# Layer-normed selective state-space block, gated by a feed-forward branch, plus residual

A Trainium2 kernel in raw Bass, and a series of changes to it. Each change is traced through the code, then its result is given.

Each of four trips of a hardware loop processes one batch of 512 tokens: layer norm, input projection with a four-tap convolution, a selective scan in 32 units, a feed-forward branch in 11 tiles run between the scan units, gating, output projection and the residual add. The sync engine loads weights and inputs, the tensor engine multiplies and transposes into eight PSUM tensors, and the scalar, vector and gpsimd engines share the elementwise work. The buffer `S` is reused through views (`xt`, `acc_r`, `tmp_r`, `ssm`, `sg_r`, `xres`, `o_r`) of which those that share storage are live one after another within a batch. Order between engines comes from counting semaphores, whose wait values inside the loop grow with the batch index; in this kernel `yg_done` and `og_done` are each raised once by a memset before the loop, so their waits carry a `1 +`.

## The reference

~~~python
import numpy as np
import jax
import jax.numpy as jnp
def _softmax(x, axis=-1):
    return jax.nn.softmax(x, axis=axis)
def _gelu(x):
    return jax.nn.gelu(x, approximate=True)
def _silu(x):
    return jax.nn.silu(x)
def _sigmoid(x):
    return jax.nn.sigmoid(x)
def _layernorm(x, axis=-1, eps=1e-05):
    m = jnp.mean(x, axis=axis, keepdims=True)
    v = jnp.var(x, axis=axis, keepdims=True)
    return (x - m) / jnp.sqrt(v + eps)
def _scatter_add(tgt, idx, src, axis=0):
    return tgt.at[idx].add(src)
def _segment_sum(src, seg, n):
    return jax.ops.segment_sum(src, seg, n)
kernel_name = 'mk_recurrent_d1_jaxref_r8_84aeb4'
def setup_inputs(seed: int=0):
    np.random.seed(seed)
    _w = jnp.asarray
    def _L0_attn_setup():
        import jax, jax.numpy as jnp
        import numpy as np
        H = 512
        D = 1024
        N = 16
        K = 4
        R = 32
        BATCH = 1
        L = 256
        EPS = 1e-06
        def _rmsnorm(x, w):
            return x * jax.lax.rsqrt(jnp.mean(x * x, axis=-1, keepdims=True) + EPS) * w
        key = jax.random.key(seed)
        ks = jax.random.split(key, 10)
        s = 0.02
        return {'hidden_states': jax.random.normal(ks[0], (BATCH, L, H), jnp.float32), 'W_in': jax.random.normal(ks[1], (2 * D, H), jnp.float32) * s, 'conv_w': jax.random.normal(ks[2], (D, K), jnp.float32) * s, 'conv_b': jax.random.normal(ks[3], (D,), jnp.float32) * s, 'Wx': jax.random.normal(ks[4], (R + 2 * N, D), jnp.float32) * s, 'dt_ln_w': jnp.ones((R,), jnp.float32), 'b_ln_w': jnp.ones((N,), jnp.float32), 'c_ln_w': jnp.ones((N,), jnp.float32), 'Wdt': jax.random.normal(ks[5], (D, R), jnp.float32) * s, 'dt_bias': jax.random.normal(ks[6], (D,), jnp.float32) * s, 'A': -jnp.exp(jax.random.normal(ks[7], (D, N), jnp.float32) * 0.5), 'D_param': jnp.ones((D,), jnp.float32), 'W_out': jax.random.normal(ks[8], (H, D), jnp.float32) * s}
    _L0_attn_in = _L0_attn_setup()
    def _L0_ffn_setup():
        import jax, jax.numpy as jnp
        import numpy as np
        HIDDEN = 512
        INTER = 1376
        key = jax.random.key(seed)
        k0, k1, k2, k3 = jax.random.split(key, 4)
        scale_h = 1.0 / np.sqrt(HIDDEN)
        scale_i = 1.0 / np.sqrt(INTER)
        return {'x': jax.random.normal(k0, (4, 32, HIDDEN), dtype=jnp.float32), 'w_gate': jax.random.normal(k1, (INTER, HIDDEN), dtype=jnp.float32) * scale_h, 'w_up': jax.random.normal(k2, (INTER, HIDDEN), dtype=jnp.float32) * scale_h, 'w_down': jax.random.normal(k3, (HIDDEN, INTER), dtype=jnp.float32) * scale_i}
    _L0_ffn_in = _L0_ffn_setup()
    _d = {'L0_attn_hidden_states': _L0_attn_in['hidden_states'], 'L0_attn_W_in': _L0_attn_in['W_in'], 'L0_attn_conv_w': _L0_attn_in['conv_w'], 'L0_attn_conv_b': _L0_attn_in['conv_b'], 'L0_attn_Wx': _L0_attn_in['Wx'], 'L0_attn_dt_ln_w': _L0_attn_in['dt_ln_w'], 'L0_attn_b_ln_w': _L0_attn_in['b_ln_w'], 'L0_attn_c_ln_w': _L0_attn_in['c_ln_w'], 'L0_attn_Wdt': _L0_attn_in['Wdt'], 'L0_attn_dt_bias': _L0_attn_in['dt_bias'], 'L0_attn_A': _L0_attn_in['A'], 'L0_attn_D_param': _L0_attn_in['D_param'], 'L0_attn_W_out': _L0_attn_in['W_out'], 'L0_ffn_w_gate': _L0_ffn_in['w_gate'], 'L0_ffn_w_up': _L0_ffn_in['w_up'], 'L0_ffn_w_down': _L0_ffn_in['w_down']}
    _x0 = _d['L0_attn_hidden_states']
    _d['L0_attn_hidden_states'] = jax.random.normal(jax.random.fold_in(jax.random.key(seed), 1), (4, 512, 512), dtype=_x0.dtype)
    del _x0
    return _d
def reference(L0_attn_hidden_states, L0_attn_W_in, L0_attn_conv_w, L0_attn_conv_b, L0_attn_Wx, L0_attn_dt_ln_w, L0_attn_b_ln_w, L0_attn_c_ln_w, L0_attn_Wdt, L0_attn_dt_bias, L0_attn_A, L0_attn_D_param, L0_attn_W_out, L0_ffn_w_gate, L0_ffn_w_up, L0_ffn_w_down):
    def _L0_attn_ref(hidden_states, W_in, conv_w, conv_b, Wx, dt_ln_w, b_ln_w, c_ln_w, Wdt, dt_bias, A, D_param, W_out):
        import jax, jax.numpy as jnp
        import numpy as np
        H = 512
        D = 1024
        N = 16
        K = 4
        R = 32
        BATCH = 1
        L = 256
        EPS = 1e-06
        def _rmsnorm(x, w):
            return x * jax.lax.rsqrt(jnp.mean(x * x, axis=-1, keepdims=True) + EPS) * w
        proj = hidden_states @ W_in.T
        u, gate = jnp.split(proj, 2, axis=-1)
        x = jnp.transpose(u, (0, 2, 1))
        x = jax.lax.conv_general_dilated(x, conv_w[:, None, :], window_strides=(1,), padding=[(K - 1, 0)], dimension_numbers=('NCH', 'OIH', 'NCH'), feature_group_count=D)
        u = jax.nn.silu(jnp.transpose(x, (0, 2, 1)) + conv_b)
        ssm_p = u @ Wx.T
        dt, Bm, Cm = jnp.split(ssm_p, [R, R + N], axis=-1)
        dt = _rmsnorm(dt, dt_ln_w)
        Bm = _rmsnorm(Bm, b_ln_w)
        Cm = _rmsnorm(Cm, c_ln_w)
        delta = jax.nn.softplus(dt @ Wdt.T + dt_bias)
        def step(state, xs):
            d_t, B_t, C_t, u_t = xs
            dA = jnp.exp(d_t[..., None] * A)
            state = dA * state + (d_t * u_t)[..., None] * B_t[:, None, :]
            y_t = jnp.einsum('bdn,bn->bd', state, C_t)
            return (state, y_t)
        init = jnp.zeros((hidden_states.shape[0], D, N), hidden_states.dtype)
        xs = (jnp.swapaxes(delta, 0, 1), jnp.swapaxes(Bm, 0, 1), jnp.swapaxes(Cm, 0, 1), jnp.swapaxes(u, 0, 1))
        _, ys = jax.lax.scan(step, init, xs)
        y = jnp.swapaxes(ys, 0, 1) + u * D_param
        y = y * jax.nn.silu(gate)
        return y @ W_out.T
    def _L0_ffn_ref(x, w_gate, w_up, w_down):
        import jax, jax.numpy as jnp
        import numpy as np
        HIDDEN = 512
        INTER = 1376
        gate = jax.nn.silu(jnp.einsum('bsh,ih->bsi', x, w_gate))
        up = jnp.einsum('bsh,ih->bsi', x, w_up)
        return jnp.einsum('bsi,hi->bsh', gate * up, w_down)
    x = L0_attn_hidden_states
    xn = _layernorm(x, axis=-1)
    s = _L0_attn_ref(xn, L0_attn_W_in, L0_attn_conv_w, L0_attn_conv_b, L0_attn_Wx, L0_attn_dt_ln_w, L0_attn_b_ln_w, L0_attn_c_ln_w, L0_attn_Wdt, L0_attn_dt_bias, L0_attn_A, L0_attn_D_param, L0_attn_W_out)
    g = _silu(_L0_ffn_ref(xn, L0_ffn_w_gate, L0_ffn_w_up, L0_ffn_w_down))
    x = x + s * g
    return x
_drawn_inputs = setup_inputs
def setup_inputs(seed=0):
    import zlib
    import numpy as np
    out = dict(_drawn_inputs(seed))
    spreads = {'L0_attn_dt_ln_w': (1.0, 0.2),
     'L0_attn_b_ln_w': (1.0, 0.2),
     'L0_attn_c_ln_w': (1.0, 0.2),
     'L0_attn_D_param': (1.0, 0.2)}
    factors = {}
    for name, (base, spread) in spreads.items():
        noise = np.random.default_rng([zlib.crc32(name.encode()), seed]).standard_normal(out[name].shape)
        drawn = base * np.exp(spread * noise) if base else spread * noise
        out[name] = jnp.asarray(drawn.astype(out[name].dtype))
    for name, factor in factors.items():
        out[name] = (out[name] * factor).astype(out[name].dtype)
    return out
~~~

## The kernel

This version passes the check below.

~~~python
import numpy as np
import concourse.bass as bass
from concourse import mybir
from concourse.alu_op_type import AluOpType as ALU
from contextlib import ExitStack
NB, T, H, D, N, R, KC, I = 4, 512, 512, 1024, 16, 32, 4, 1376
P = 128
KH, KD, KI, TC = H // P, D // P, -(-I // P), T // P
HF = 2
JH = KD // HF
JQ = 2
QH = JH // JQ
UNITS = N * HF
F = R + 2 * N
LN_EPS, RMS_EPS = 1e-5, 1e-6
WD_RING, B_RING, S_RING = 3, 4, 3
def build(nc, x, w_in, w_out, w_x, w_dt, conv_w, conv_b, dt_b, a_par, d_par, ln_w, w_gu, w_dn, ident_d, out):
    fp32 = mybir.dt.float32
    ACT = mybir.ActivationFunctionType
    AX = mybir.AxisListType
    ctx = ExitStack()
    with ctx:
        def sb(name, shape):
            return ctx.enter_context(nc.sbuf_tensor("sb_" + name, shape, fp32))
        def sem(name):
            return ctx.enter_context(nc.semaphore(name))
        wout = sb("wout", [P, KD, H])
        wx = sb("wx", [P, KD, F])
        wdt = sb("wdt", [R, D])
        cw = sb("cw", [P, KD, KC])
        cb = sb("cb", [P, KD])
        dtb = sb("dtb", [P, KD])
        apar = sb("apar", [P, KD, N])
        dpar = sb("dpar", [P, KD])
        lnw = sb("lnw", [P, F])
        ident = sb("ident", [P, P])
        half = sb("half", [P, 3 * TC])
        win = sb("win", [P, KH, D])
        wgu = sb("wgu", [P, 2, 2, KH, P])
        wdn = sb("wdn", [P, WD_RING, H])
        xnT = sb("xnT", [P, KH, T])
        u = sb("u", [P, KD, T])
        delta = sb("delta", [P, KD, T])
        v = sb("v", [P, KD, T])
        nrm = sb("nrm", [P, TC, F])
        dtB = sb("dtB", [R + N, T])
        bb = sb("bb", [P, B_RING, T])
        dA = sb("dA", [P, S_RING, JQ, T])
        dBu = sb("dBu", [P, S_RING, JQ, T])
        h = sb("h", [P, 2, JH, T])
        yT = sb("yT", [P, TC, D])
        gffn = sb("gffn", [P, TC, H])
        S = sb("S", [P, KI, T])
        stats = sb("stats", [P, TC, 6])
        mv = sb("mv", [P, 3, TC])
        rstd = sb("rstd", [P, 2, TC])
        ms = sb("ms", [P, 3, TC, 3])
        xt = S[:, 0:TC, :]
        acc_r = [S[:, 4 + r, :] for r in range(2)]
        tmp_r = [S[:, 6 + r, :] for r in range(2)]
        ssm = S[:, 10, 0:TC * F].rearrange("p (c f) -> p c f", f=F)
        sg_r = [S[:, r, :] for r in range(2)]
        xres = S[:, 4:4 + TC, :]
        o_r = [S[:, 8 + r, :] for r in range(2)]
        pj = [ctx.enter_context(nc.psum_tensor(f"pj{i}", [P, T], fp32)) for i in range(4)]
        hT = [ctx.enter_context(nc.psum_tensor(f"hT{i}", [P, T], fp32)) for i in range(TC)]
        b_dram = nc.dram_tensor("b_rows", [N, T], fp32, kind="Internal").ap()
        const_in = sem("const_in")
        init_done = sem("init_done")
        x_in = sem("x_in")
        win_in = sem("win_in")
        ln_stat = sem("ln_stat")
        ln_aggr = sem("ln_aggr")
        ln_var = sem("ln_var")
        ln_rstd = sem("ln_rstd")
        xn_done = sem("xn_done")
        xT_ps = sem("xT_ps")
        xT_done = sem("xT_done")
        u_ps = sem("u_ps")
        tap0_done = sem("tap0_done")
        tap_done = sem("tap_done")
        ue_done = sem("ue_done")
        ur_done = sem("ur_done")
        u_done = sem("u_done")
        ssm_ps = sem("ssm_ps")
        sq_done = sem("sq_done")
        ms_done = sem("ms_done")
        mse_done = sem("mse_done")
        rms_done = sem("rms_done")
        nm_done = sem("nm_done")
        nrm_done = sem("nrm_done")
        dtT_ps = sem("dtT_ps")
        dtT_done = sem("dtT_done")
        b_out = sem("b_out")
        b_in = [sem(f"b_in{r}") for r in range(B_RING)]
        z_ps = sem("z_ps")
        sp_done = sem("sp_done")
        lin_done = sem("lin_done")
        del_done = sem("del_done")
        v_done = sem("v_done")
        dA_done = sem("dA_done")
        dBu_done = sem("dBu_done")
        scan_done = sem("scan_done")
        hT_ps = sem("hT_ps")
        y_done = sem("y_done")
        wgu_in = [sem(f"wgu_in{r}") for r in range(2)]
        wdn_in = [sem(f"wdn_in{r}") for r in range(WD_RING)]
        fg_ps = sem("fg_ps")
        fu_ps = sem("fu_ps")
        fe_done = sem("fe_done")
        fr_done = sem("fr_done")
        fs_done = sem("fs_done")
        f_done = sem("f_done")
        dn_used = sem("dn_used")
        ge_done = sem("ge_done")
        gr_done = sem("gr_done")
        g_done = sem("g_done")
        gt_ps = sem("gt_ps")
        yb_ps = sem("yb_ps")
        gte_done = sem("gte_done")
        gtr_done = sem("gtr_done")
        sg_done = sem("sg_done")
        yu_done = sem("yu_done")
        yg_done = sem("yg_done")
        o_ps = sem("o_ps")
        og_done = sem("og_done")
        o_done = sem("o_done")
        xr_in = sem("xr_in")
        out_dma = [sem(f"out_dma{r}") for r in range(2)]
        consts = [(wout, w_out), (wx, w_x), (wdt, w_dt), (cw, conv_w), (cb, conv_b), (dtb, dt_b),
                  (apar, a_par), (dpar, d_par), (ident, ident_d)]
        N_CONST = 16 * (len(consts) + 1)
        def ffn_slots(i):
            first_down = 2 * KI
            if i < first_down:
                return i // 2, i % 2, []
            share = [first_down + (t * (UNITS - first_down)) // KI for t in range(KI)]
            return None, None, [t for t in range(KI) if share[t] == i]
        block = ctx.enter_context(nc.Block())
        @block.sync
        def _(sp):
            for dst, src in consts:
                sp.dma_start(dst[:], src).then_inc(const_in, 16)
            sp.dma_start(lnw[:, :], ln_w.partition_broadcast(P)).then_inc(const_in, 16)
            with sp.Fori(0, NB) as b:
                sp.wait_ge(yg_done, 1 + b * KD)
                sp.dma_start(xt, x[bass.ds(b, 1), :, :].rearrange("o (c p) h -> p (o c) h", p=P)).then_inc(x_in, 16)
                sp.dma_start(win[:, :, :], w_in[0]).then_inc(win_in, 16)
                for t in range(2):
                    sp.dma_start(wgu[:, t % 2], w_gu[t]).then_inc(wgu_in[t % 2], 16)
                for t in range(WD_RING):
                    sp.dma_start(wdn[:, t, :], w_dn[t]).then_inc(wdn_in[t], 16)
                sp.wait_ge(dtT_done, b + 1)
                sp.dma_start(b_dram, dtB[R:R + N, :]).then_inc(b_out, 16)
                sp.wait_ge(b_out, (b + 1) * 16)
                for n in range(B_RING):
                    sp.dma_start(bb[:, n, :], b_dram[n, :].partition_broadcast(P)).then_inc(b_in[n], 16)
                sp.wait_ge(u_ps, (b + 1) * KD)
                sp.dma_start(win[:, :, :], w_in[1]).then_inc(win_in, 16)
                for n in range(N):
                    if n + B_RING < N:
                        sp.wait_ge(dBu_done, b * UNITS * QH + (n + 1) * HF * QH)
                        m = n + B_RING
                        sp.dma_start(bb[:, m % B_RING, :], b_dram[m, :].partition_broadcast(P)).then_inc(b_in[m % B_RING], 16)
                    if n + 2 < KI:
                        sp.wait_ge(fu_ps, b * KI + n + 1)
                        sp.dma_start(wgu[:, n % 2], w_gu[n + 2]).then_inc(wgu_in[n % 2], 16)
                for t in range(WD_RING, KI):
                    sp.wait_ge(dn_used, b * KI + t - WD_RING + 1)
                    sp.dma_start(wdn[:, t % WD_RING, :], w_dn[t]).then_inc(wdn_in[t % WD_RING], 16)
                sp.wait_ge(dn_used, (b + 1) * KI)
                sp.dma_start(xres, x[bass.ds(b, 1), :, :].rearrange("o (c p) h -> p (o c) h", p=P)).then_inc(xr_in, 16)
        @block.scalar
        def _(act):
            nc.scalar.preload_act_table_set("natural_log_exp_and_others")
            act.wait_ge(const_in, N_CONST)
            act.wait_ge(init_done, 3)
            with act.Fori(0, NB) as b:
                for k in range(KH):
                    act.wait_ge(xT_ps, b * KH + k + 1)
                    nc.scalar.copy(xnT[:, k, :], pj[k][:, :]).then_inc(xT_done, 1)
                for j in range(KD + 1):
                    if j < KD:
                        act.wait_ge(u_ps, b * KD + j + 1)
                        if j >= 2:
                            act.wait_ge(u_done, b * KD + j - 1)
                        nc.scalar.activation(acc_r[j % 2], pj[j % 4][:, :], ACT.Identity, bias=cb[:, j:j + 1],
                                             scale=cw[:, j, KC - 1:KC]).then_inc(tap0_done, 1)
                    if j > 0:
                        i = j - 1
                        act.wait_ge(tap_done, (b * KD + i + 1) * (KC - 1))
                        nc.scalar.activation(tmp_r[i % 2], acc_r[i % 2], ACT.Exp, scale=-1.0).then_inc(ue_done, 1)
                        act.wait_ge(ue_done, b * 2 * KD + 2 * i + 1)
                        nc.scalar.activation(tmp_r[i % 2], tmp_r[i % 2], ACT.Identity, bias=1.0).then_inc(ue_done, 1)
                act.wait_ge(ssm_ps, b + 1)
                p_ssm = pj[0][:, 0:TC * F].rearrange("p (c f) -> p c f", f=F)
                nc.scalar.activation(nrm[:, :, :], p_ssm, ACT.Square).then_inc(sq_done, 1)
                nc.scalar.copy(ssm[:, :, :], p_ssm).then_inc(sq_done, 1)
                act.wait_ge(dtT_ps, b + 1)
                nc.scalar.copy(dtB[:, :], pj[1][0:R + N, :]).then_inc(dtT_done, 1)
                for j in range(KD):
                    act.wait_ge(z_ps, b * KD + j + 1)
                    if j >= 2:
                        act.wait_ge(del_done, b * KD + j - 1)
                    a = acc_r[j % 2]
                    k = b * 3 * KD + 3 * j
                    nc.scalar.activation(a, pj[j % 4][:, :], ACT.Abs, bias=dtb[:, j:j + 1]).then_inc(sp_done, 1)
                    act.wait_ge(sp_done, k + 1)
                    nc.scalar.activation(a, a, ACT.Exp, scale=-1.0).then_inc(sp_done, 1)
                    act.wait_ge(sp_done, k + 2)
                    nc.scalar.activation(a, a, ACT.Ln, bias=1.0).then_inc(sp_done, 1)
                def silu_den(dst, src, done, count):
                    nc.scalar.activation(dst, src, ACT.Exp, scale=-1.0).then_inc(done, 1)
                    act.wait_ge(done, count + 1)
                    nc.scalar.activation(dst, dst, ACT.Identity, bias=1.0).then_inc(done, 1)
                for i in range(UNITS):
                    n, hf = i // HF, i % HF
                    for q in range(QH):
                        s = i * QH + q
                        if i == 0:
                            act.wait_ge(del_done, b * KD + (q + 1) * JQ)
                        elif i == 1:
                            act.wait_ge(del_done, b * KD + JH + (q + 1) * JQ)
                        if s >= S_RING:
                            act.wait_ge(scan_done, b * UNITS * QH + s - S_RING + 1)
                        for e in range(JQ):
                            j = hf * JH + q * JQ + e
                            last = nc.scalar.activation(dA[:, s % S_RING, e, 1:T], delta[:, j, 1:T], ACT.Exp,
                                                        scale=apar[:, j, n:n + 1])
                        last.then_inc(dA_done, 1)
                    if i >= 2 and i % 2 == 0 and (i - 2) // 2 < KI:
                        t = (i - 2) // 2
                        act.wait_ge(fg_ps, b * KI + t + 1)
                        if t >= TC:
                            act.wait_ge(fs_done, b * KI + t - TC + 1)
                        silu_den(gffn[:, t % TC, :], pj[2 * t % 4][:, :], fe_done, b * 2 * KI + 2 * t)
                act.wait_ge(dn_used, (b + 1) * KI)
                for c in range(TC):
                    if c == 0:
                        act.wait_ge(fs_done, (b + 1) * KI)
                    silu_den(gffn[:, c, :], pj[c][:, :], ge_done, b * 2 * TC + 2 * c)
                for j in range(KD):
                    act.wait_ge(gt_ps, b * KD + j + 1)
                    if j >= 2:
                        act.wait_ge(yg_done, 1 + b * KD + j - 1)
                    silu_den(sg_r[j % 2], pj[j % 2][:, :], gte_done, b * 2 * KD + 2 * j)
                for c in range(TC):
                    act.wait_ge(o_done, b * TC + c + 1)
                    act.dma_start(out[bass.ds(b, 1), c * P:(c + 1) * P, :].rearrange("o p h -> p (o h)"),
                                  o_r[c % 2]).then_inc(out_dma[c % 2], 16)
                for r in range(2):
                    act.wait_ge(out_dma[r], (b + 1) * TC * 8)
        @block.gpsimd
        def _(pool):
            pool.wait_ge(init_done, 3)
            with pool.Fori(0, NB) as b:
                pool.wait_ge(ln_var, b + 1)
                nc.gpsimd.tensor_tensor(rstd[:, 1, :], rstd[:, 0, :], half[:, 0:TC], ALU.pow).then_inc(ln_rstd, 1)
                for j in range(KD):
                    pool.wait_ge(ur_done, b * KD + j + 1)
                    nc.gpsimd.tensor_tensor(u[:, j, :], acc_r[j % 2], tmp_r[j % 2], ALU.mult).then_inc(u_done, 1)
                pool.wait_ge(mse_done, (b + 1) * 2)
                nc.gpsimd.tensor_tensor(ms[:, 2].rearrange("p c g -> p (c g)"), ms[:, 1].rearrange("p c g -> p (c g)"),
                                        half[:, :], ALU.pow).then_inc(rms_done, 1)
                for j in range(KD):
                    pool.wait_ge(sp_done, b * 3 * KD + 3 * (j + 1))
                    pool.wait_ge(lin_done, b * KD + j + 1)
                    nc.gpsimd.tensor_tensor(delta[:, j, :], acc_r[j % 2], tmp_r[j % 2], ALU.add).then_inc(del_done, 1)
                    pool.wait_ge(del_done, b * KD + j + 1)
                    nc.gpsimd.tensor_tensor(v[:, j, :], delta[:, j, :], u[:, j, :], ALU.mult).then_inc(v_done, 1)
                pool.wait_ge(v_done, (b + 1) * KD)
                for i in range(UNITS):
                    n, hf = i // HF, i % HF
                    if hf == 0:
                        pool.wait_ge(b_in[n % B_RING], b * (N // B_RING) * 16 + (n // B_RING + 1) * 16)
                    for q in range(QH):
                        s = i * QH + q
                        j = hf * JH + q * JQ
                        if s >= S_RING:
                            pool.wait_ge(scan_done, b * UNITS * QH + s - S_RING + 1)
                        nc.gpsimd.tensor_tensor(dBu[:, s % S_RING, :, :], v[:, j:j + JQ, :],
                                                bb[:, n % B_RING, :].unsqueeze(1).to_broadcast([P, JQ, T]),
                                                ALU.mult).then_inc(dBu_done, 1)
                for j in range(KD):
                    pool.wait_ge(sg_done, b * KD + j + 1)
                    pool.wait_ge(yu_done, b * KD + j + 1)
                    nc.gpsimd.tensor_tensor(u[:, j, :], u[:, j, :], sg_r[j % 2], ALU.mult).then_inc(yg_done, 1)
                pool.wait_ge(xr_in, (b + 1) * 16)
                for c in range(TC):
                    pool.wait_ge(og_done, 1 + b * TC + c + 1)
                    nc.gpsimd.tensor_tensor(o_r[c % 2], o_r[c % 2], xres[:, c, :], ALU.add).then_inc(o_done, 1)
        @block.vector
        def _(dve):
            nc.vector.memset(half[:, :], -0.5).then_inc(init_done, 1)
            for e in range(JQ):
                nc.vector.memset(dA[:, :, e, 0:1], 0.0).then_inc(init_done, 1)
            nc.vector.memset(mv[:, 0, :], 0.0).then_inc(yg_done, 1)
            nc.vector.memset(mv[:, 1, :], 0.0).then_inc(og_done, 1)
            dve.wait_ge(const_in, N_CONST)
            with dve.Fori(0, NB) as b:
                dve.wait_ge(x_in, (b + 1) * 16)
                for c in range(TC):
                    nc.vector.bn_stats(stats[:, c, :], xt[:, c, :]).then_inc(ln_stat, 1)
                dve.wait_ge(ln_stat, (b + 1) * TC)
                nc.vector.tensor_tensor(mv[:, 0, :], stats[:, :, 1], stats[:, :, 4], ALU.add).then_inc(ln_aggr, 1)
                nc.vector.tensor_tensor(mv[:, 1, :], stats[:, :, 1], stats[:, :, 4], ALU.subtract).then_inc(ln_aggr, 1)
                nc.vector.tensor_tensor(mv[:, 2, :], stats[:, :, 2], stats[:, :, 5], ALU.add).then_inc(ln_aggr, 1)
                dve.wait_ge(ln_aggr, b * 6 + 3)
                nc.vector.tensor_scalar(mv[:, 0, :], mv[:, 0, :], 0.5, None, ALU.mult).then_inc(ln_aggr, 1)
                nc.vector.tensor_tensor(mv[:, 1, :], mv[:, 1, :], mv[:, 1, :], ALU.mult).then_inc(ln_aggr, 1)
                nc.vector.tensor_scalar(mv[:, 2, :], mv[:, 2, :], 1.0 / H, LN_EPS, ALU.mult, ALU.add).then_inc(ln_aggr, 1)
                dve.wait_ge(ln_aggr, b * 6 + 6)
                nc.vector.scalar_tensor_tensor(out=rstd[:, 0, :], in0=mv[:, 1, :], scalar=0.25, in1=mv[:, 2, :],
                                               op0=ALU.mult, op1=ALU.add).then_inc(ln_var, 1)
                dve.wait_ge(ln_rstd, b + 1)
                for c in range(TC):
                    nc.vector.tensor_scalar(xt[:, c, :], xt[:, c, :], mv[:, 0, c:c + 1], rstd[:, 1, c:c + 1],
                                            ALU.subtract, ALU.mult).then_inc(xn_done, 1)
                for j in range(KD):
                    dve.wait_ge(u_ps, b * KD + j + 1)
                    for k in range(1, KC):
                        if k == 1:
                            dve.wait_ge(tap0_done, b * KD + j + 1)
                        else:
                            dve.wait_ge(tap_done, (b * KD + j) * (KC - 1) + k - 1)
                        nc.vector.scalar_tensor_tensor(
                            out=acc_r[j % 2][:, k:T], in0=pj[j % 4][:, 0:T - k], scalar=cw[:, j, KC - 1 - k:KC - k],
                            in1=acc_r[j % 2][:, k:T], op0=ALU.mult, op1=ALU.add).then_inc(tap_done, 1)
                    dve.wait_ge(ue_done, b * 2 * KD + 2 * (j + 1))
                    nc.vector.reciprocal(tmp_r[j % 2], tmp_r[j % 2]).then_inc(ur_done, 1)
                dve.wait_ge(sq_done, (b + 1) * 2)
                nc.vector.tensor_reduce(ms[:, 0, :, 0:1], nrm[:, :, 0:R], AX.X, ALU.add).then_inc(ms_done, 1)
                nc.vector.tensor_reduce(ms[:, 0, :, 1:3], nrm[:, :, R:F].rearrange("p c (g n) -> p c g n", n=N),
                                        AX.X, ALU.add).then_inc(ms_done, 1)
                dve.wait_ge(ms_done, (b + 1) * 2)
                nc.vector.tensor_scalar(ms[:, 1, :, 0:1], ms[:, 0, :, 0:1], 1.0 / R, RMS_EPS, ALU.mult, ALU.add).then_inc(mse_done, 1)
                nc.vector.tensor_scalar(ms[:, 1, :, 1:3], ms[:, 0, :, 1:3], 1.0 / N, RMS_EPS, ALU.mult, ALU.add).then_inc(mse_done, 1)
                dve.wait_ge(rms_done, b + 1)
                nc.vector.tensor_tensor(nrm[:, :, 0:R], ssm[:, :, 0:R], ms[:, 2, :, 0:1].to_broadcast([P, TC, R]),
                                        ALU.mult).then_inc(nm_done, 1)
                nc.vector.tensor_tensor(nrm[:, :, R:F].rearrange("p c (g n) -> p c g n", n=N),
                                        ssm[:, :, R:F].rearrange("p c (g n) -> p c g n", n=N),
                                        ms[:, 2, :, 1:3].unsqueeze(3).to_broadcast([P, TC, 2, N]),
                                        ALU.mult).then_inc(nm_done, 1)
                dve.wait_ge(nm_done, (b + 1) * 2)
                nc.vector.tensor_tensor(nrm[:, :, :], nrm[:, :, :], lnw[:, :].unsqueeze(1).to_broadcast([P, TC, F]),
                                        ALU.mult).then_inc(nrm_done, 1)
                for j in range(KD):
                    dve.wait_ge(z_ps, b * KD + j + 1)
                    dve.wait_ge(sp_done, b * 3 * KD + 3 * j + 1)
                    if j >= 2:
                        dve.wait_ge(del_done, b * KD + j - 1)
                    nc.vector.tensor_scalar(tmp_r[j % 2], pj[j % 4][:, :], dtb[:, j:j + 1], 0.0,
                                            ALU.add, ALU.max).then_inc(lin_done, 1)
                def add_state(i, c):
                    n, hf = i // HF, i % HF
                    y = yT[:, c, hf * JH * P:(hf + 1) * JH * P]
                    cn = nrm[:, c, R + N + n:R + N + n + 1]
                    dve.wait_ge(hT_ps, b * UNITS * TC + i * TC + c + 1)
                    if n == 0:
                        nc.vector.tensor_scalar(y, hT[c][:, :], cn, None, ALU.mult).then_inc(y_done, 1)
                    else:
                        dve.wait_ge(y_done, b * UNITS * TC + (i - HF) * TC + c + 1)
                        nc.vector.scalar_tensor_tensor(out=y, in0=hT[c][:, :], scalar=cn, in1=y,
                                                       op0=ALU.mult, op1=ALU.add).then_inc(y_done, 1)
                def ffn_tile(t):
                    g, up = pj[2 * t % 4], pj[(2 * t + 1) % 4]
                    dve.wait_ge(fe_done, b * 2 * KI + 2 * (t + 1))
                    nc.vector.reciprocal(gffn[:, t % TC, :], gffn[:, t % TC, :]).then_inc(fr_done, 1)
                    dve.wait_ge(fr_done, b * KI + t + 1)
                    nc.vector.tensor_tensor(S[:, t, :], g[:, :], gffn[:, t % TC, :], ALU.mult).then_inc(fs_done, 1)
                    dve.wait_ge(fu_ps, b * KI + t + 1)
                    dve.wait_ge(fs_done, b * KI + t + 1)
                    nc.vector.tensor_tensor(S[:, t, :], S[:, t, :], up[:, :], ALU.mult).then_inc(f_done, 1)
                for i in range(UNITS):
                    for q in range(QH):
                        s = i * QH + q
                        dve.wait_ge(dA_done, b * UNITS * QH + s + 1)
                        dve.wait_ge(dBu_done, b * UNITS * QH + s + 1)
                        if i >= 2 and q == 0:
                            dve.wait_ge(hT_ps, b * UNITS * TC + (i - 1) * TC)
                        nc.vector.tensor_tensor_scan(
                            h[:, i % 2, q * JQ:(q + 1) * JQ, :].rearrange("p j t -> p (j t)"),
                            dA[:, s % S_RING].rearrange("p j t -> p (j t)"),
                            dBu[:, s % S_RING].rearrange("p j t -> p (j t)"),
                            0.0, ALU.mult, ALU.add).then_inc(scan_done, 1)
                        if i > 0:
                            for c in range(q * TC // QH, (q + 1) * TC // QH):
                                add_state(i - 1, c)
                    if i >= 2 and i % 2 == 0 and (i - 2) // 2 < KI:
                        ffn_tile((i - 2) // 2)
                for c in range(TC):
                    add_state(UNITS - 1, c)
                for c in range(TC):
                    dve.wait_ge(ge_done, b * 2 * TC + 2 * (c + 1))
                    nc.vector.reciprocal(gffn[:, c, :], gffn[:, c, :]).then_inc(gr_done, 1)
                    dve.wait_ge(gr_done, b * TC + c + 1)
                    nc.vector.tensor_tensor(gffn[:, c, :], pj[c][:, :], gffn[:, c, :], ALU.mult).then_inc(g_done, 1)
                for j in range(KD):
                    dve.wait_ge(yb_ps, b * KD + j + 1)
                    nc.vector.scalar_tensor_tensor(out=u[:, j, :], in0=u[:, j, :], scalar=dpar[:, j:j + 1],
                                                   in1=pj[2 + j % 2][:, :], op0=ALU.mult, op1=ALU.add).then_inc(yu_done, 1)
                    dve.wait_ge(gte_done, b * 2 * KD + 2 * (j + 1))
                    nc.vector.reciprocal(sg_r[j % 2], sg_r[j % 2]).then_inc(gtr_done, 1)
                    dve.wait_ge(gtr_done, b * KD + j + 1)
                    nc.vector.tensor_tensor(sg_r[j % 2], pj[j % 2][:, :], sg_r[j % 2], ALU.mult).then_inc(sg_done, 1)
                for c in range(TC):
                    dve.wait_ge(o_ps, b * TC + c + 1)
                    if c >= 2:
                        dve.wait_ge(out_dma[c % 2], b * TC * 8 + c // 2 * 16)
                    nc.vector.tensor_tensor(o_r[c % 2], pj[c][:, :], gffn[:, c, :], ALU.mult).then_inc(og_done, 1)
        @block.tensor
        def _(pe):
            pe.wait_ge(const_in, N_CONST)
            with pe.Fori(0, NB) as b:
                pe.wait_ge(og_done, 1 + b * TC)
                for k in range(KH):
                    for c in range(TC):
                        if k == 0:
                            pe.wait_ge(xn_done, b * TC + c + 1)
                        last = nc.tensor.transpose(pj[k][:, c * P:(c + 1) * P], xt[:, c, k * P:(k + 1) * P], ident[:, :])
                    last.then_inc(xT_ps, 1)
                pe.wait_ge(xT_done, (b + 1) * KH)
                pe.wait_ge(win_in, b * 32 + 16)
                for j in range(KD):
                    if j >= 4:
                        pe.wait_ge(tap_done, (b * KD + j - 3) * (KC - 1))
                    for k in range(KH):
                        last = nc.tensor.matmul(pj[j % 4][:, :], win[:, k, j * P:(j + 1) * P], xnT[:, k, :],
                                                start=(k == 0), stop=(k == KH - 1))
                    last.then_inc(u_ps, 1)
                pe.wait_ge(u_done, (b + 1) * KD)
                for c in range(TC):
                    for j in range(KD):
                        last = nc.tensor.matmul(pj[0][:, c * F:(c + 1) * F], u[:, j, c * P:(c + 1) * P], wx[:, j, :],
                                                start=(j == 0), stop=(j == KD - 1))
                last.then_inc(ssm_ps, 1)
                pe.wait_ge(nrm_done, b + 1)
                for c in range(TC):
                    last = nc.tensor.matmul(pj[1][0:F, c * P:(c + 1) * P], nrm[:, c, :], ident[:, :], start=True, stop=True)
                last.then_inc(dtT_ps, 1)
                pe.wait_ge(dtT_done, b + 1)
                for j in range(KD):
                    if j >= 4:
                        pe.wait_ge(lin_done, b * KD + j - 3)
                    nc.tensor.matmul(pj[j % 4][:, :], wdt[:, j * P:(j + 1) * P], dtB[0:R, :],
                                     start=True, stop=True).then_inc(z_ps, 1)
                def ffn_part(t, part):
                    if part == 0:
                        pe.wait_ge(wgu_in[t % 2], b * 16 * ((KI + 1 - t % 2) // 2) + 16 * (t // 2 + 1))
                        if t < 2:
                            pe.wait_ge(lin_done, b * KD + 6 + 2 * t)
                        else:
                            pe.wait_ge(f_done, b * KI + t - 1)
                    for k in range(KH):
                        last = nc.tensor.matmul(pj[(2 * t + part) % 4][:, :], wgu[:, t % 2, part, k, :], xnT[:, k, :],
                                                start=(k == 0), stop=(k == KH - 1))
                    last.then_inc(fu_ps if part else fg_ps, 1)
                def ffn_down(t):
                    slot, turns = t % WD_RING, (KI + WD_RING - 1 - t % WD_RING) // WD_RING
                    pe.wait_ge(wdn_in[slot], b * 16 * turns + 16 * (t // WD_RING + 1))
                    pe.wait_ge(f_done, b * KI + (KI if t == 0 else t + 1))
                    for c in range(TC):
                        last = nc.tensor.matmul(pj[c][:, :], S[:, t, c * P:(c + 1) * P], wdn[:, slot, :],
                                                start=(t == 0), stop=(t == KI - 1))
                    last.then_inc(dn_used, 1)
                for i in range(UNITS):
                    pe.wait_ge(scan_done, b * UNITS * QH + (i + 1) * QH)
                    for c in range(TC):
                        if i > 0:
                            pe.wait_ge(y_done, b * UNITS * TC + (i - 1) * TC + c + 1)
                        for j in range(JH):
                            last = nc.tensor.transpose(hT[c][:, j * P:(j + 1) * P], h[:, i % 2, j, c * P:(c + 1) * P],
                                                       ident[:, :])
                        last.then_inc(hT_ps, 1)
                    t, part, downs = ffn_slots(i)
                    if t is not None:
                        ffn_part(t, part)
                    for t in downs:
                        ffn_down(t)
                pe.wait_ge(win_in, (b + 1) * 32)
                pe.wait_ge(y_done, (b + 1) * UNITS * TC)
                pe.wait_ge(g_done, (b + 1) * TC)
                for j in range(KD):
                    if j >= 2:
                        pe.wait_ge(sg_done, b * KD + j - 1)
                    for k in range(KH):
                        last = nc.tensor.matmul(pj[j % 2][:, :], win[:, k, j * P:(j + 1) * P], xnT[:, k, :],
                                                start=(k == 0), stop=(k == KH - 1))
                    last.then_inc(gt_ps, 1)
                    for c in range(TC):
                        last = nc.tensor.transpose(pj[2 + j % 2][:, c * P:(c + 1) * P], yT[:, c, j * P:(j + 1) * P],
                                                   ident[:, :])
                    last.then_inc(yb_ps, 1)
                pe.wait_ge(yg_done, 1 + (b + 1) * KD)
                for c in range(TC):
                    for j in range(KD):
                        last = nc.tensor.matmul(pj[c][:, :], u[:, j, c * P:(c + 1) * P], wout[:, j, :],
                                                start=(j == 0), stop=(j == KD - 1))
                    last.then_inc(o_ps, 1)
def kernel(**inputs):
    import concourse.bacc as bacc
    from concourse.bass_utils import run_bass_kernel_spmd
    def get(name):
        return np.asarray(inputs[name])
    def tiles(w):
        return np.ascontiguousarray(w.reshape(-1, P, w.shape[1]).transpose(1, 0, 2))
    def pad(w):
        return np.concatenate([w, np.zeros((KI * P - I, w.shape[1]), w.dtype)])
    w_in = get("L0_attn_W_in").T
    gate_up = [pad(get(f"L0_ffn_{n}")).T.reshape(KH, P, KI, P) for n in ("w_gate", "w_up")]
    arrays = {
        "x": get("L0_attn_hidden_states"),
        "w_in": np.stack([tiles(w_in[:, :D]), tiles(w_in[:, D:])]),
        "w_out": tiles(get("L0_attn_W_out").T),
        "w_x": tiles(get("L0_attn_Wx").T),
        "w_dt": get("L0_attn_Wdt").T,
        "conv_w": tiles(get("L0_attn_conv_w")),
        "conv_b": get("L0_attn_conv_b").reshape(KD, P).T,
        "dt_b": get("L0_attn_dt_bias").reshape(KD, P).T,
        "a_par": tiles(get("L0_attn_A")),
        "d_par": get("L0_attn_D_param").reshape(KD, P).T,
        "ln_w": np.concatenate([get("L0_attn_dt_ln_w"), get("L0_attn_b_ln_w"), get("L0_attn_c_ln_w")]),
        "w_gu": np.stack(gate_up).transpose(3, 2, 0, 1, 4),
        "w_dn": pad(get("L0_ffn_w_down").T).reshape(KI, P, H),
        "ident": np.eye(P, dtype=np.float32),
    }
    nc = bacc.Bacc("TRN2", target_bir_lowering=False, num_devices=1)
    args = []
    for name in arrays:
        arrays[name] = np.ascontiguousarray(arrays[name])
        args.append(nc.dram_tensor(name, arrays[name].shape, mybir.dt.float32, kind="ExternalInput").ap())
    out = nc.dram_tensor("out", (NB, T, H), mybir.dt.float32, kind="ExternalOutput").ap()
    build(nc, *args, out)
    r = run_bass_kernel_spmd(nc, [arrays], core_ids=[0])
    return r.results[0]["out"]
~~~

## The check

Each version is built for the chip and then run in the instruction-level simulator with its race detector on. The run must end, and the outputs must be finite and agree with the reference within bounds. A version can fail by a data race (a PSUM bank conflict among them), a semaphore race, a deadlock, NaN or inf, wrong values, a read of memory that it has not written, or a refusal by the build. The simulator fills memory that was never written with NaN and refuses most reads of bytes that still belong to an earlier tile.

## Change 1, to the kernel above

~~~diff
--- before.py
+++ after.py
@@ -143,9 +143,11 @@
                 sp.dma_start(dst[:], src).then_inc(const_in, 16)
             sp.dma_start(lnw[:, :], ln_w.partition_broadcast(P)).then_inc(const_in, 16)
             with sp.Fori(0, NB) as b:
-                sp.wait_ge(yg_done, 1 + b * KD)
+                sp.wait_ge(yg_done, b * KD)
+                sp.wait_ge(sg_done, b * KD)
                 sp.dma_start(xt, x[bass.ds(b, 1), :, :].rearrange("o (c p) h -> p (o c) h", p=P)).then_inc(x_in, 16)
                 sp.dma_start(win[:, :, :], w_in[0]).then_inc(win_in, 16)
+                sp.wait_ge(dn_used, b * KI)
                 for t in range(2):
                     sp.dma_start(wgu[:, t % 2], w_gu[t]).then_inc(wgu_in[t % 2], 16)
                 for t in range(WD_RING):
@@ -170,6 +172,11 @@
                     sp.dma_start(wdn[:, t % WD_RING, :], w_dn[t]).then_inc(wdn_in[t % WD_RING], 16)
                 sp.wait_ge(dn_used, (b + 1) * KI)
                 sp.dma_start(xres, x[bass.ds(b, 1), :, :].rearrange("o (c p) h -> p (o c) h", p=P)).then_inc(xr_in, 16)
+                for c in range(TC):
+                    sp.wait_ge(o_done, b * TC + c + 1)
+                    sp.dma_start(out[bass.ds(b, 1), c * P:(c + 1) * P, :].rearrange("o p h -> p (o h)"), o_r[c % 2]).then_inc(out_dma[c % 2], 16)
+            for r in range(2):
+                sp.wait_ge(out_dma[r], NB * TC * 8)
         @block.scalar
         def _(act):
             nc.scalar.preload_act_table_set("natural_log_exp_and_others")
@@ -242,14 +249,8 @@
                 for j in range(KD):
                     act.wait_ge(gt_ps, b * KD + j + 1)
                     if j >= 2:
-                        act.wait_ge(yg_done, 1 + b * KD + j - 1)
+                        act.wait_ge(yg_done, b * KD + j - 1)
                     silu_den(sg_r[j % 2], pj[j % 2][:, :], gte_done, b * 2 * KD + 2 * j)
-                for c in range(TC):
-                    act.wait_ge(o_done, b * TC + c + 1)
-                    act.dma_start(out[bass.ds(b, 1), c * P:(c + 1) * P, :].rearrange("o p h -> p (o h)"),
-                                  o_r[c % 2]).then_inc(out_dma[c % 2], 16)
-                for r in range(2):
-                    act.wait_ge(out_dma[r], (b + 1) * TC * 8)
         @block.gpsimd
         def _(pool):
             pool.wait_ge(init_done, 3)
@@ -287,15 +288,13 @@
                     nc.gpsimd.tensor_tensor(u[:, j, :], u[:, j, :], sg_r[j % 2], ALU.mult).then_inc(yg_done, 1)
                 pool.wait_ge(xr_in, (b + 1) * 16)
                 for c in range(TC):
-                    pool.wait_ge(og_done, 1 + b * TC + c + 1)
+                    pool.wait_ge(og_done, b * TC + c + 1)
                     nc.gpsimd.tensor_tensor(o_r[c % 2], o_r[c % 2], xres[:, c, :], ALU.add).then_inc(o_done, 1)
         @block.vector
         def _(dve):
             nc.vector.memset(half[:, :], -0.5).then_inc(init_done, 1)
             for e in range(JQ):
                 nc.vector.memset(dA[:, :, e, 0:1], 0.0).then_inc(init_done, 1)
-            nc.vector.memset(mv[:, 0, :], 0.0).then_inc(yg_done, 1)
-            nc.vector.memset(mv[:, 1, :], 0.0).then_inc(og_done, 1)
             dve.wait_ge(const_in, N_CONST)
             with dve.Fori(0, NB) as b:
                 dve.wait_ge(x_in, (b + 1) * 16)
@@ -367,6 +366,8 @@
                     g, up = pj[2 * t % 4], pj[(2 * t + 1) % 4]
                     dve.wait_ge(fe_done, b * 2 * KI + 2 * (t + 1))
                     nc.vector.reciprocal(gffn[:, t % TC, :], gffn[:, t % TC, :]).then_inc(fr_done, 1)
+                    if t in (8, 9):
+                        dve.wait_ge(out_dma[t % 2], b * TC * 8)
                     dve.wait_ge(fr_done, b * KI + t + 1)
                     nc.vector.tensor_tensor(S[:, t, :], g[:, :], gffn[:, t % TC, :], ALU.mult).then_inc(fs_done, 1)
                     dve.wait_ge(fu_ps, b * KI + t + 1)
@@ -413,7 +414,7 @@
         def _(pe):
             pe.wait_ge(const_in, N_CONST)
             with pe.Fori(0, NB) as b:
-                pe.wait_ge(og_done, 1 + b * TC)
+                pe.wait_ge(og_done, b * TC)
                 for k in range(KH):
                     for c in range(TC):
                         if k == 0:
@@ -492,7 +493,7 @@
                         last = nc.tensor.transpose(pj[2 + j % 2][:, c * P:(c + 1) * P], yT[:, c, j * P:(j + 1) * P],
                                                    ident[:, :])
                     last.then_inc(yb_ps, 1)
-                pe.wait_ge(yg_done, 1 + (b + 1) * KD)
+                pe.wait_ge(yg_done, (b + 1) * KD)
                 for c in range(TC):
                     for j in range(KD):
                         last = nc.tensor.matmul(pj[c][:, :], u[:, j, c * P:(c + 1) * P], wout[:, j, :],
~~~

Output DMAs move to the sync queue, both seeding memsets go with the matching offsets, sync's batch-start waits change, and `ffn_tile` gains `out_dma` waits. Two things are to be checked: whether `S[:, 8]` and `S[:, 9]` are rewritten only after the output DMAs have read `o_r`, and whether the scalar engine's next-batch writes to `acc_r` and `tmp_r` follow gpsimd's reads of `xres`.

`o_r[0]` and `o_r[1]` are `S[:, 8]` and `S[:, 9]`. A batch has TC = 4 output DMAs, two per slot, so each `out_dma[r]` gains 32, which is `TC * 8`. Tile 8 waits on `out_dma[0]` and tile 9 on `out_dma[1]` for `b * TC * 8` before the product into `S[:, t, :]`. That is every DMA of the earlier batches, all issued by sync before its batch b, so both rewrites follow the reads.

`xres` is `S[:, 4:4 + TC, :]`, the storage of `acc_r` (4, 5) and `tmp_r` (6, 7). gpsimd's additions that read it raise `o_done`, and sync waits for all four before its next `xt` load. From that load `x_in`, `xn_done`, `xT_ps`, `xT_done` and `u_ps` lead to the first `acc_r` write. `tmp_r` is written later still, after `tap_done`.

Without the memsets, every wait on `yg_done` and `og_done` has lost its 1. Sync's `b * KD` now counts all eight gpsimd products per batch, the last readers of `sg_r`.

Verdict: it passes the check.

Result: the version passed the check.

## Change 2, on top of change 1

~~~diff
--- before.py
+++ after.py
@@ -366,8 +366,6 @@
                     g, up = pj[2 * t % 4], pj[(2 * t + 1) % 4]
                     dve.wait_ge(fe_done, b * 2 * KI + 2 * (t + 1))
                     nc.vector.reciprocal(gffn[:, t % TC, :], gffn[:, t % TC, :]).then_inc(fr_done, 1)
-                    if t in (8, 9):
-                        dve.wait_ge(out_dma[t % 2], b * TC * 8)
                     dve.wait_ge(fr_done, b * KI + t + 1)
                     nc.vector.tensor_tensor(S[:, t, :], g[:, :], gffn[:, t % TC, :], ALU.mult).then_inc(fs_done, 1)
                     dve.wait_ge(fu_ps, b * KI + t + 1)
~~~

The vector engine's `out_dma` waits at tiles 8 and 9 of `ffn_tile` are removed. Two things are to be checked: whether the previous batch's output DMAs have finished reading `o_r` before `ffn_tile` writes `S[:, 8]` and `S[:, 9]`, and whether the remaining `out_dma` waits, at `c >= 2`, keep each later write of `o_r` behind the DMA that reads the same slot.

Sync issues a batch's four output DMAs and then, in its next trip, the `xt` load, all on its own queue. That load spans 128 partitions and so runs on 16 SDMA engines. The vector engine passes `dve.wait_ge(x_in, (b + 1) * 16)` only when all 16 have posted. The Trainium skill's page "DMA: Bandwidth & Descriptors" states that within one queue of one SDMA engine, a completed later descriptor means the earlier ones have finished reading. The output descriptors precede the load's on every engine they use, so the previous batch's reads of `o_r` are over at that wait. `ffn_tile` comes after it in the vector program, so its writes to `S[:, 8]` and `S[:, 9]` are ordered.

Each slot's `out_dma` gains 16 per DMA, 32 per batch. At `c` = 2 or 3 the vector engine waits for `b * TC * 8 + 16`: the earlier batches plus the slot's first DMA of this batch. The slot's second DMA needs `o_done` from an addition that needs this very product, so it cannot fill the count. The products at `c` = 0 and 1 stand behind `x_in`.

Verdict: it passes the check.

Result: the version passed the check.

## Change 3, to the kernel above

~~~diff
--- before.py
+++ after.py
@@ -413,7 +413,7 @@
         def _(pe):
             pe.wait_ge(const_in, N_CONST)
             with pe.Fori(0, NB) as b:
-                pe.wait_ge(og_done, 1 + b * TC)
+                pe.wait_ge(og_done, b * TC)
                 for k in range(KH):
                     for c in range(TC):
                         if k == 0:
~~~

The tensor engine's wait on `og_done` at the start of each batch drops its `1 +`, while the memset that increments `og_done` stays. Two things are to be checked: whether the first batch's transposes need nothing that the memset's increment signalled, and whether the `og_done` and `xn_done` waits together keep each later batch's transposes into `pj` behind the vector engine's last product reading `pj[3]`.

The memset that raises `og_done` writes `mv[:, 1, :]`, which only the vector engine uses. At b = 0 the tensor engine's wait asks for 0. The transposes then read `ident`, covered by `const_in`, and `xt[:, c, :]`, covered by `xn_done` at `b * TC + c + 1`, and they are the first writes to `pj`. They need nothing from the memset.

The product at `c` = 3 reads `pj[3]` and is the fourth of its batch. At b = 1 the tensor engine asks for 4, which the memset and the products at `c` = 0 to 2 already supply, so this wait alone leaves `c` = 3 uncovered.

gpsimd waits for `og_done` of `1 + b * TC + c + 1`. At `c` = 3 of the first batch that is 5, the memset and all four products. Its `pow` that raises `ln_rstd` for the next batch follows that wait in its program. The vector engine waits for `ln_rstd` before any product that raises `xn_done`, and the transposes wait for `xn_done`. So every later transpose into `pj` comes after the read of `pj[3]`.

Verdict: it passes the check.

Result: the version passed the check.
